# A change to a kernel

A Trainium2 kernel in raw Bass. Each change is traced through the code before it is run; then its result is given, and at the end why.

## The inputs

From the reference program:

~~~python
kernel_name = 'mk_seq_preln_d1_jaxref_r4_11a00e'
~~~

The reference program's inputs, by name, type and shape:

~~~text
L0_attn_x: float32 [2, 2048, 1024]
L0_attn_Wq_d: float32 [1024, 12]
L0_attn_bq_d: float32 [12]
L0_attn_W_qk: float32 [12, 128]
L0_attn_b_qk: float32 [128]
L0_attn_Wkv_d: float32 [1024, 4]
L0_attn_bkv_d: float32 [4]
L0_attn_Wv_u: float32 [4, 1024]
L0_attn_bv_u: float32 [1024]
L0_attn_Wo: float32 [1024, 1024]
L0_attn_bo: float32 [1024]
L0_ffn_lora_A: float32 [8, 16, 1024]
L0_ffn_lora_B: float32 [8, 1024, 16]
L0_ffn_W: float32 [1024, 1024]
L0_ffn_bias: float32 [1024]
L0_ffn_lora_weights: float32 [8]
~~~

## The kernel

This version passes the check below. Parts that the changes do not touch are left out, as marked.

~~~python
from contextlib import ExitStack
import concourse.bass as bass
from concourse import mybir
F32 = mybir.dt.float32
F32R = mybir.dt.float32r
BF16 = mybir.dt.bfloat16
I32 = mybir.dt.int32
ALU = mybir.AluOpType
ACT = mybir.ActivationFunctionType
AX = mybir.AxisListType
P = 128
N = 512
def build_block(nc, x, wq_d, bq_d, w_qk, b_qk, wkv_d, bkv_d, wv_u, bv_u, wo, bo,
                lora_a, lora_b, w_ffn, bias_ffn, lora_w, out):
    B, S, D = x.shape
    QL = wq_d.shape[1]
    L = wkv_d.shape[1]
    H = w_qk.shape[1] // L
    HD = wv_u.shape[1] // H
    NL, RANK = lora_a.shape[0], lora_a.shape[1]
    LORA_SCALE = 2.0
    EPS = 1e-5
    SCALE = L ** -0.5
    BOUND_LIMIT = 30.0
    T = B * S
    CHUNKS = T // N
    CB = S // N
    TT = N // P
    KT = S // P
    KB = D // P
    G4 = H // 4
    W5 = L + 1
    PARTS = 3
    ROWS = PARTS * W5
    QROW = 96
# ... lines 36 to 38 left out
    qd = nc.dram_tensor("q_parts", [H, ROWS, T], BF16, kind="Internal").ap()
    with ExitStack() as ctx:
        def sb(name, shape, dt):
            return ctx.enter_context(nc.sbuf_tensor(name, shape, dt))
        def sem(name):
            return ctx.enter_context(nc.semaphore(name))
        ps = ctx.enter_context(nc.psum_tensor("ps", [P, 8, N], F32))
        ident = sb("ident", [P, P], F32)
# ... lines 47 to 56 left out
        lora_bt = sb("lora_bt", [P, D], F32)
# ... lines 58 to 66 left out
        AREA = 2 * KB * D
        area_at = nc.sbuf_base
        area = sb("area", [P, AREA], F32)
        w_eff = nc.alloc_sbuf_tensor_at("w_eff", [P, 2, KB, D], F32R, offset=area_at)
# ... lines 71 to 75 left out
        CW = 3 * W5
# ... lines 77 to 79 left out
        probs = sb("probs", [P, 2, 4 * N], F32)
        q_parts = nc.alloc_sbuf_tensor_at("q_parts_sb", [P, 2, PARTS, N], BF16, offset=probs_at)
        lat = nc.alloc_sbuf_tensor_at("lat", [P, 2, N], F32, offset=probs_at + 4 * PARTS * N)
        down_part = nc.alloc_sbuf_tensor_at("down_part", [P, N], F32, offset=probs_at + 4 * (PARTS + 2) * N)
        part_b = nc.alloc_sbuf_tensor_at("part_b", [P, 2, N], BF16, offset=probs_at + 4 * (PARTS + 3) * N)
        part_f = sb("part_f", [P, 2, N], F32)
# ... lines 86 to 99 left out
        shift_min = sb("shift_min", [P, B + 1], F32)
        tight_f = sb("tight_f", [1, 1], F32)
        tight = sb("tight", [1, 1], I32)
# ... lines 103 to 105 left out
        w_stage = [y, xn]
# ... lines 107 to 126 left out
        v_set, v_ln, v_lat, v_shift, v_rec, v_hi = (sem(n) for n in ("v_set", "v_ln", "v_lat", "v_shift", "v_rec", "v_hi"))
        prep_ps = sem("prep_ps")
        prep_ok = sem("prep_ok")
# ... lines 130 to 134 left out
        down_done = sem("down_done")
        part_ready = sem("part_ready")
        spread_ps = sem("spread_ps")
# ... lines 138 to 144 left out
        p_own = sem("p_own")
        q_split = sem("q_split")
        q_stored = [sem("q_stored0"), sem("q_stored1")]
# ... lines 148 to 151 left out
        shift_split = sem("shift_split")
# ... lines 153 to 155 left out
        tight_ps = sem("tight_ps")
        tight_ok = sem("tight_ok")
# ... lines 158 to 163 left out
        m_split = sem("m_split")
        m_read = sem("m_read")
        m_stored = sem("m_stored")
        q_loaded = [sem("q_loaded0"), sem("q_loaded1")]
        s_ready = sem("s_ready")
        exp_done = sem("exp_done")
        pv_done = sem("pv_done")
# ... lines 171 to 184 left out
        W_IN = 6 * 16
        LORA_IN = (6 + KB) * 16
        PAIRS = 2 * KT
        UNITS = 2 * TT
        START = 2
        START_AT_2 = (t_moved, lat_ready, caug_ready, q_read, lat_split, caug_ps, q_ps, part_ready, spread_ps,
                      t_ready, ffn_moved, y_ready, proj_ready, o_back, ffn_ready)
        Q_STORES = 16 * PARTS
        SHIFTS = 16 * PARTS * CHUNKS
        SCORE_SLOTS = 3
        SUMS, SHARED = 6, 7
        TILE_STEPS = 2 + 3 * KB
        TURN_AT = 18 + 2 * TILE_STEPS
        TILE_AT = [18, 18 + TILE_STEPS, TURN_AT + 2, TURN_AT + 2 + TILE_STEPS]
        STORE_AT = [min(-(-(at + TILE_STEPS) // KT), G4 - 1) for at in TILE_AT]
        LOAD_AT = [min(g + 1, G4 - 1) for g in STORE_AT]
        PREP_LORA, PREP_VO, PREP_PART, PREP_BIAS, PREP_W = 2, 4, 6, 8, 10
        PREP_ALL = PREP_W + 2 * KB
        @block.sync
        def _(sp):
            for s in START_AT_2:
# ... lines 206 to 208 left out
            def first_tiles(half):
                for t in range(TT):
                    sp.dma_start(x_tiles[half][:, t, :], x_t[half * TT + t]).then_inc(x_in[half][t], 16)
# ... lines 212 to 225 left out
            def load_tiles(c, half):
                for t in range(TT):
                    sp.wait_ge(xn_ready, c * TT + t + 1)
                    sp.dma_start(x_tiles[half][:, t, :], x_t[(c + 2) * TT + t]).then_inc(x_in[half][t], 16)
            def store_q(c, slot):
                sp.wait_ge(q_split, c + 1)
                for k in range(PARTS):
                    sp.dma_start(qd[:, k * W5:k * W5 + L, bass.ds(c * N, N)], q_parts[:, slot, k, :]).then_inc(q_stored[slot], 16)
            for half in range(2):
                load_tiles(half, half)
# ... lines 236 to 239 left out
            def store_shifts(b):
                sp.wait_ge(shift_split, b + 1)
                for j in range(CB):
                    for k in range(PARTS):
                        sp.dma_start(qd[:, k * W5 + L, (b * CB + j) * N:(b * CB + j + 1) * N],
                                     shift_parts[32 * j:32 * j + H, k, :]).then_inc(shift_stored, 16)
            def load_q(c, g, slot, done):
                src = qd[bass.ds(g * 4, 4), :, bass.ds(c * N, N)].rearrange("h r n -> r h n")
                for j in range(PARTS):
                    sp.dma_start(q_in[32 * j:32 * j + ROWS, slot], src).then_inc(done, 16)
            for c in (CHUNKS - 4, CHUNKS - 3):
                store_q(c, c % 2)
            store_shifts(0)
            for c in (CHUNKS - 2, CHUNKS - 1):
                store_q(c, c % 2)
            for slot in range(2):
                sp.wait_ge(q_stored[slot], Q_STORES * (1 + CHUNKS // 2))
            sp.wait_ge(shift_stored, SHIFTS // 2)
            sp.wait_ge(q_zero, 1)
            load_q(0, 0, 0, q_loaded[0])
            store_shifts(1)
            sp.wait_ge(shift_stored, SHIFTS)
            sp.wait_ge(tight_ok, 1)
            with sp.If(sp.value_load(tight[:, :], min_val=0, max_val=1) < 1):
                with sp.Fori(0, CHUNKS) as c:
# ... lines 265 to 269 left out
                    for k in range(PARTS):
                        sp.dma_start(qd[:, k * W5 + L, bass.ds(c * N, N)], shift_parts[0:H, k, :]).then_inc(m_stored, 16)
                    sp.wait_ge(m_stored, PARTS * 16)
                    sp.sem_inc(m_stored, -PARTS * 16)
                sp.wait_ge(q_loaded[0], PARTS * 16)
                sp.sem_inc(q_loaded[0], -PARTS * 16)
                load_q(0, 0, 0, q_loaded[0])
            sp.wait_ge(t_ready, START + CHUNKS * KB)
            sp.dma_start(wv_in, wv_u).then_inc(lora_in, 16)
            for a in range(KB):
# ... lines 280 to 284 left out
            def load_w():
                for half in range(2):
                    sp.wait_ge(prep_ps, PREP_PART + half)
                    sp.dma_start(w_stage[half][:, :, :], w_ffn[half * 4 * P:(half + 1) * 4 * P, :]
                                 .rearrange("(a p) n -> p a n", p=P)).then_inc(stage_in[half], 16)
            def load_x(c, t, first):
                if first:
                    sp.wait_ge(prep_ps, PREP_W + KB - 1)
                else:
                    sp.wait_ge(out_done[t], c * 16)
                sp.dma_start(y[:, t, :], x_t[c * TT + t]).then_inc(x_back[t], 16)
            def store_out(p, t):
                sp.wait_ge(ffn_moved, START + (p * TT + t + 1) * 2)
                sp.dma_start(out_t[p * TT + t], y[:, t, :]).then_inc(out_done[t], 16)
            def beside_attention(c, first, last):
                for g in range(G4):
                    if not (first and g == 0):
                        sp.wait_ge(s_ready, PAIRS * (c * G4 + g))
                    if g < G4 - 1:
                        load_q(c, g + 1, (g + 1) % 2, q_loaded[(g + 1) % 2])
# ... lines 305 to 324 left out
        def _(pool):
            pool.memset(ident[:, :], 0.0).then_inc(pool_zero, 1)
            pool.wait_ge(pool_zero, 1)
            pool.affine_select(out=ident[:, :], in_=ident[:, :], compare_op=ALU.not_equal, fill=1.0, base=0,
                               pattern=[[-1, P]], channel_multiplier=1).then_inc(const_ok, 1)
            pool.memset(ones[:, :], 1.0).then_inc(const_ok, 1)
            pool.memset(w_down[:, :, :], 0.0).then_inc(const_ok, 1)
            pool.memset(spread[:, :], 0.0).then_inc(const_ok, 1)
            pool.memset(key_t[:, :], 0.0).then_inc(const_ok, 1)
            pool.memset(c_wide[:, :, :], 0.0).then_inc(const_ok, 1)
            pool.memset(q_in[:, :, :, :], 0.0).then_inc(q_zero, 1)
            with pool.Fori(0, CHUNKS // 2) as i:
                for slot in range(2):
                    cols = bass.ds((i * 2 + slot) * N, N)
                    rest, parts = part_f[:, 1, :], q_parts[:, slot]
                    pool.wait_ge(q_here[slot], 2)
                    pool.tensor_tensor(rest, q_f32[:, cols], parts[:, 0, :], ALU.subtract).then_inc(p_own, 1)
                    pool.wait_ge(p_own, 1)
                    pool.tensor_copy(parts[:, 1, :], rest).then_inc(p_own, 1)
                    pool.wait_ge(p_own, 2)
                    pool.tensor_tensor(parts[:, 2, :], rest, parts[:, 1, :], ALU.subtract).then_inc(p_own, 1)
                    pool.wait_ge(p_own, 3)
                    pool.sem_inc(q_here[slot], -2)
                    pool.sem_inc(p_own, -3)
                    pool.sem_inc(q_split, 1)
            pool.wait_ge(prep_ok, PREP_W)
            with pool.Fori(0, CHUNKS) as c:
                for t in range(TT):
                    pool.wait_ge(x_back[t], (c + 1) * 16)
                    pool.tensor_tensor(y[:, t, :], y[:, t, :], attn_bias[:, :], ALU.add).then_inc(xb_ready, 1)
                for t in range(TT):
                    pool.wait_ge(xn_ready, (CHUNKS + c) * TT + t + 1)
                    pool.tensor_tensor(y[:, t, :], y[:, t, :], ffn_bias[:, :], ALU.add).then_inc(yb_ready, 1)
        @block.scalar
        def _(act):
            act.sem_inc(down_done, KB)
            def normalise(c, slot, t):
                if t == 0:
                    act.wait_ge(norm_ready, c + 1)
                nc.scalar.activation(xn_tiles[slot][:, t, :], x_tiles[slot][:, t, :], ACT.Identity,
                                     bias=nw[:, slot, 2, t:t + 1], scale=nw[:, slot, 3, t:t + 1]).then_inc(xn_ready, 1)
            def move_turned(c, kb):
                act.wait_ge(t_ready, START + c * KB + kb + 1)
                act.wait_ge(down_done, c * KB + kb + 1)
                nc.scalar.activation(x_turned[:, kb, :], ps[:, kb % 4, :], ACT.Copy).then_inc(t_moved, 1)
            def move_latents(c, slot):
                act.wait_ge(lat_split, START + c - 1)
                act.wait_ge(spread_ps, START + c + 1)
                nc.scalar.activation(lat[:, slot, :], ps[:, 5, :], ACT.Identity, bias=down_bias[:, 0:1]
                                     ).then_inc(lat_ready, 1)
            def move_products(c, slot, rounds):
                act.wait_ge(caug_ps, START + c + 1)
                nc.scalar.activation(c_wide[:, bass.ds(c * TT, TT), CW:CW + W5],
                                     ps[:, 6, :].rearrange("p (t m) -> p t m", t=TT)[:, :, 0:W5], ACT.Copy
                                     ).then_inc(caug_ready, 1)
                act.wait_ge(q_stored[slot], Q_STORES * (rounds + 1))
                act.wait_ge(q_ps, START + c + 1)
                nc.scalar.activation(q_parts[:, slot, 0, :], ps[:, 7, :], ACT.Identity, bias=bqk_sb[:, 1:2], scale=SCALE
                                     ).then_inc(q_here[slot], 1)
                nc.scalar.activation(q_f32[:, bass.ds(c * N, N)], ps[:, 7, :], ACT.Identity, bias=bqk_sb[:, 1:2], scale=SCALE
                                     ).then_inc(q_here[slot], 1)
                nc.scalar.activation(q_abs[:, bass.ds(c, 1), :].rearrange("p a n -> p (a n)"), ps[:, 7, :], ACT.Abs,
                                     bias=bqk_sb[:, 1:2], scale=SCALE).then_inc(q_read, 1)
            def move_chunk(c, slot, rounds, first=False, last=False):
                for kb in range(KB):
                    move_turned(c, kb)
                    if kb == 1 and not first:
                        move_latents(c - 1, 1 - slot)
                    if kb == 4 and not first:
                        move_products(c - 1, 1 - slot, rounds)
                    if kb in (2, 3, 5, 6) and not last:
                        if kb == 2 and not first:
                            act.wait_ge(t_ready, START + c * KB)
                        normalise(c + 1, 1 - slot, (2, 3, 5, 6).index(kb))
                act.wait_ge(spread_ps, START + c)
                act.wait_ge(down_done, (c + 2) * KB)
                nc.scalar.activation(down_part[:, :], ps[:, 4, :], ACT.Copy).then_inc(part_ready, 1)
            for t in range(TT):
                normalise(0, 0, t)
            act.wait_ge(down_ok, 3)
            move_chunk(0, 0, 0, first=True)
            with act.Fori(0, CHUNKS // 2 - 1) as i:
                for half in range(2):
                    move_chunk(i * 2 + half + 1, 1 - half, i)
            move_chunk(CHUNKS - 1, 1, CHUNKS // 2 - 1, last=True)
            move_latents(CHUNKS - 1, 1)
            move_products(CHUNKS - 1, 1, CHUNKS // 2 - 1)
            act.wait_ge(tight_ok, 1)
            with act.If(act.value_load(tight[:, :], min_val=0, max_val=1) < 1):
                with act.Fori(0, CHUNKS) as c:
                    nc.scalar.activation(lat[:, 0, :], q_f32[:, bass.ds(c * N, N)], ACT.Abs).then_inc(m_abs, 1)
                    act.wait_ge(m_used, 1)
                    act.sem_inc(m_used, -1)
            def exps(c, first):
                for g in range(G4):
                    for kt in range(KT):
                        for pair in range(2):
                            i = 2 * kt + pair
                            act.wait_ge(s_ready, (c * G4 + g) * PAIRS + i + 1)
                            if pair == 0 and not (first and g == 0 and kt < 2):
                                act.wait_ge(pv_done, (c * G4 + g) * KT + kt - 1)
                            nc.scalar.activation(probs[:, kt % 2, bass.ts(pair, 2 * N)],
                                                 ps[:, 2 * (i % SCORE_SLOTS):2 * (i % SCORE_SLOTS) + 2, :]
                                                 .rearrange("p a n -> p (a n)"),
                                                 ACT.Exp).then_inc(exp_done, 1)
# ... lines 430 to 433 left out
        def _(pe):
            pe.wait_ge(w_in, W_IN)
            pe.wait_ge(const_ok, 6)
            pe.wait_ge(down_ok, 1)
            nc.tensor.matmul(ps[:, 7, 0:1], bias_row, ones[0:1, 0:1], start=True, stop=True).then_inc(bias_ps, 1)
            pe.wait_ge(down_ok, 3)
            def turn_x(c, slot, kb):
                if kb >= 4:
                    pe.wait_ge(t_moved, START + c * KB + kb - 3)
                for t in range(TT):
                    last = nc.tensor.transpose(ps[:, kb % 4, bass.ts(t, P)], xn_tiles[slot][:, t, bass.ts(kb, P)], ident[:, :])
                last.then_inc(t_ready, 1)
            def down(c, k):
                pe.wait_ge(t_moved, START + c * KB + k + 1)
                if k == 0:
                    pe.wait_ge(part_ready, START + c)
                i = k % 4
                nc.tensor.matmul(ps[32 * i:32 * i + 32, 4, :], w_down[:, k, :], x_turned[:, k, :], start=(k < 4), stop=(k >= 4)
                                 ).then_inc(down_done, 1)
            def sum_parts(c):
                if isinstance(c, int) and c == CHUNKS - 3:
                    pe.wait_ge(bound_w_ready, 1)
                if isinstance(c, int) and c == CHUNKS - 2:
                    pe.wait_ge(shift_split, 1)
                pe.wait_ge(part_ready, START + c + 1)
                pe.wait_ge(lat_ready, START + c)
                nc.tensor.matmul(ps[:, 5, :], spread[:, :], down_part[:, :], start=True, stop=True).then_inc(spread_ps, 1)
            def use_latents(c, slot):
                pe.wait_ge(lat_ready, START + c + 1)
                pe.wait_ge(caug_ready, START + c)
                for t in range(TT):
                    last = nc.tensor.transpose(ps[:, 6, bass.ts(t, P)], lat[:, slot, bass.ts(t, P)], ident[:, :])
                last.then_inc(caug_ps, 1)
                pe.wait_ge(q_read, START + c)
                nc.tensor.matmul(ps[:, 7, :], wqk_sb[QROW:QROW + QL, :], lat[QROW:QROW + QL, slot, :], start=True, stop=True
                                 ).then_inc(q_ps, 1)
            def largest(b):
                pe.wait_ge(c_max_ready, b + 1)
                nc.tensor.matmul(ps[:, 5, 0:1], sel_latent[:, :], c_maxb[:, b:b + 1], start=True, stop=True
                                 ).then_inc(bound_w_ps, 1)
            def bounds(b):
                pe.wait_ge(bound_w_ready, b + 1)
                for j in range(CB):
                    last = nc.tensor.matmul(ps[32 * j:32 * j + H, 5, :], bound_w[:, b, :], q_abs[:, b * CB + j, :],
                                            start=True, stop=True)
                last.then_inc(bound_ps, 1)
            def stage1(c, slot, first):
                pe.wait_ge(xn_ready, (c + 1) * TT)
                for kb in range(KB + 2):
                    if kb < KB:
                        turn_x(c, slot, kb)
                    if kb == 1 and not first:
                        sum_parts(c - 1)
                    if kb == 4 and not first:
                        use_latents(c - 1, 1 - slot)
                    if kb == 5 and isinstance(c, int) and c == CHUNKS - 3:
                        largest(0)
# ... lines 491 to 505 left out
            pe.wait_ge(min_ready, 1)
            nc.tensor.matmul(ps[0:1, 7, 0:P], shift_min[:, B:B + 1], ident[:, :], start=True, stop=True).then_inc(tight_ps, 1)
            pe.wait_ge(tight_ok, 1)
            with pe.If(pe.value_load(tight[:, :], min_val=0, max_val=1) < 1):
                for b in range(B):
                    with pe.Fori(b * CB, (b + 1) * CB) as c:
                        with pe.Fori(0, G4):
                            pe.wait_ge(m_loaded, PARTS * 16)
                            pe.sem_inc(m_loaded, -PARTS * 16)
                            for u in range(4 * TT):
# ... lines 516 to 526 left out
                        pe.sem_inc(m_abs, -1)
                        nc.tensor.matmul(ps[0:H, 6, :], bound_w[:, b, :], lat[:, 0, :], start=True, stop=False).then_inc(m_used, 1)
                        for t in range(TT):
                            last = nc.tensor.matmul(ps[0:H, 6, bass.ts(t, P)], row_max[:, t, :], ident[:, :],
                                                    start=False, stop=(t == TT - 1))
                        last.then_inc(m_sum_ps, 1)
                        pe.wait_ge(m_split, c + 1)
            def free_bank(m):
                pe.wait_ge(prep_ok, m)
            def turn_values():
                pe.wait_ge(lora_in, LORA_IN)
                for g in range(G4):
                    nc.tensor.transpose(ps[:, SHARED, bass.ts(g, L)], wv_in[:, bass.ts(g, P)], ident[0:L, 0:L])
                nc.tensor.transpose(ps[:, SHARED, G4 * L:G4 * L + G4], bv_rows, ident[0:G4, 0:G4]).then_inc(prep_ps, 1)
            def turn_lora(m):
                free_bank(m)
                for a in range(4):
                    last = nc.tensor.transpose(ps[:, SHARED, bass.ts(a, P)],
                                               lora_b_sb[:, (m - PREP_LORA) * 4 + a].rearrange("p n r -> p (n r)"), ident[:, :])
                last.then_inc(prep_ps, 1)
            def times_wo(m, weights, odd):
                half = m % 2
                if odd == 0:
                    free_bank(m)
                    pe.wait_ge(stage_in[half], 16)
                for g in range(odd, G4, 2):
                    i = g // 2
                    last = nc.tensor.matmul(ps[32 * i:32 * i + 32, SHARED, :], weights[:, g, :],
                                            w_stage[half][:, g // 2, bass.ts(g % 2, N)], start=(odd == 0), stop=(odd == 1))
                if odd == 1:
                    last.then_inc(prep_ps, 1)
            def sum_bias(m):
                free_bank(m)
                nc.tensor.matmul(ps[:, SHARED, :], ones[:, :], part_f[:, m % 2, :], start=True, stop=True
                                 ).then_inc(prep_ps, 1)
            def turn_w(k):
                m, kb, half = PREP_W + k, k % KB, k // KB
                free_bank(m)
                pe.wait_ge(stage_in[half], 32)
                if k == 4:
                    pe.wait_ge(o_normed, 1)
                for a in range(4):
                    nc.tensor.matmul(ps[:, SHARED, bass.ts(a, P)], w_stage[half][:, a, bass.ts(kb, P)], ident[:, :],
                                     start=(a == 0), stop=False)
            def add_lora(k):
                nc.tensor.matmul(ps[:, SHARED, :], lora_a_sb[:, bass.ts(k % KB, P)],
                                 lora_bt[:, bass.ts(k // KB, N)], start=False, stop=True).then_inc(prep_ps, 1)
            def prepare(g, kt):
                if g == 0 and kt == 3:
                    turn_values()
                if g == 0 and kt in (6, 9):
                    turn_lora(PREP_LORA + kt // 9)
                if g == 1 and kt % 2 == 0:
                    times_wo(PREP_VO + kt // 4, lv if kt < 8 else bv_wide, kt // 2 % 2)
                if g == 2 and kt in (4, 8):
                    sum_bias(PREP_BIAS + kt // 8)
                k, step = divmod((g - 3) * KT + kt, 5)
                if g >= 3 and step == 0:
                    turn_w(k)
                if g >= 3 and step == 2:
                    add_lora(k)
            def scores(c, b, g, kt, pair, first):
                i, at = 2 * kt + pair, 2 * ((2 * kt + pair) % SCORE_SLOTS)
                if i >= SCORE_SLOTS:
                    pe.wait_ge(exp_done, (c * G4 + g) * PAIRS + i - SCORE_SLOTS + 1)
                elif i < 2 and not (first and g == 0):
                    pe.wait_ge(exp_done, (c * G4 + g) * PAIRS - 1 + i)
                for h in (0, 1):
                    last = nc.tensor.matmul(ps[:, at + h, :], key_t[:, bass.ts(b * KT + kt, P)], q_in[:, g % 2, 2 * pair + h, :],
                                            start=True, stop=True)
                last.then_inc(s_ready, 1)
            def values(c, b, g, kt):
                at = CW - W5 * (g % 4)
                pe.wait_ge(exp_done, (c * G4 + g) * PAIRS + 2 * kt + 2)
                for h in range(4):
                    last = nc.tensor.matmul(ps[32 * h:32 * h + 32, SUMS, :], c_wide[:, b * KT + kt, at:at + 32],
                                            probs[:, kt % 2, bass.ts(h, N)], start=(kt == 0 and g % 4 == 0),
                                            stop=(kt == KT - 1 and g % 4 == 3))
                last.then_inc(pv_done, 1)
            def turn_o(c, half):
                pe.wait_ge(o_moved, 2 * c + half + 1)
                for t in range(TT):
                    last = nc.tensor.transpose(ps[:, SHARED, bass.ts(t, P)], o_sb[:, bass.ts(t, P)], ident[:, :])
                last.then_inc(o_turned, 1)
            THREE = ((0, 0), (0, 1), (1, 0))
            def turn_back(p):
                pe.wait_ge(o_normed, (p + 1) * 2)
                for t in range(TT):
                    last = nc.tensor.transpose(ps[:, SHARED, bass.ts(t, P)], o_q[:, t, :], ident[:, :])
                last.then_inc(o_back, 1)
            def project(p, t, n, bank):
                for i, (a, b) in enumerate(THREE):
                    last = nc.tensor.matmul(ps[:, bank, :], o_t[:, a, bass.ts(t, P)], w_vo[:, b, bass.ts(n, N)],
                                            start=(i == 0), stop=(i == 2))
                last.then_inc(proj_ready, 1)
            def turn_xn(p, t, u, bank):
                pe.wait_ge(xn_ready, (CHUNKS + p) * TT + t + 1)
                for a in range(4):
                    last = nc.tensor.transpose(ps[:, bank, bass.ts(a, P)], xn[:, t, bass.ts(4 * u + a, P)], ident[:, :])
                last.then_inc(t_ready, 1)
            def dense(p, t, half, kb, bank):
                for i, (a, b) in enumerate(THREE):
                    last = nc.tensor.matmul(ps[:, bank, :], xn_t[:, t % 2, a, kb, :], w_eff[:, b, kb, bass.ts(half, N)],
                                            start=(kb + i == 0), stop=(kb == KB - 1 and i == 2))
                if kb == KB - 1:
                    last.then_inc(ffn_ready, 1)
            def dense_beside(c, g, kt):
                p = c - 1
                if g == 0 and kt == 4:
                    turn_back(p)
                if g == 0 and 6 <= kt < 6 + 2 * TT:
                    t, n = divmod(kt - 6, 2)
                    if kt == 6:
                        pe.wait_ge(o_t_ready, p + 1)
                    else:
                        pe.wait_ge(y_ready, START + (p * TT + t) * 2 + n)
                    project(p, t, n, SHARED)
                for t in range(TT):
                    step = g * KT + kt - TILE_AT[t]
                    if step == 0:
                        if t == 2:
                            pe.wait_ge(o_normed, 2 * c + 1)
                        elif t:
                            pe.wait_ge(ffn_moved, START + (p * TT + t) * 2)
                        turn_xn(p, t, 0, SHARED)
                    elif step == 1:
                        pe.wait_ge(t_moved, START + CHUNKS * KB + (p * TT + t) * 2 + 1)
                        turn_xn(p, t, 1, SHARED)
                    elif 3 <= step < TILE_STEPS and step % 3 < 2:
                        half, kb = divmod((step - 3) // 3 * 2 + step % 3, KB)
                        if kb == 0 and half == 0:
                            pe.wait_ge(t_moved, START + CHUNKS * KB + (p * TT + t + 1) * 2)
                        elif kb == 0:
                            pe.wait_ge(ffn_moved, START + (p * TT + t) * 2 + 1)
                        dense(p, t, half, kb, SHARED)
            def attention(c, b, first):
                for g in range(G4):
                    pe.wait_ge(q_loaded[g % 2], (c * (G4 // 2) + g // 2 + 1) * 16 * PARTS)
                    for kt in range(KT):
                        for pair in range(2):
                            scores(c, b, g, kt, pair, first)
                        if kt == 0 and g:
                            values(c, b, g - 1, KT - 1)
                        elif kt:
                            if kt == 1 and g % 4 == 0 and not (first and g == 0):
                                pe.wait_ge(o_moved, 2 * c + g // 4)
                            values(c, b, g, kt - 1)
                        if kt == 2 and g == 0 and not first:
                            pe.wait_ge(ffn_moved, START + (c - 1) * TT * 2)
                            turn_o(c - 1, 1)
                        if first and kt == 3 and g == 4:
                            pe.wait_ge(prep_ok, PREP_W + 4)
                            turn_o(c, 0)
                        if not first and g * KT + kt == TURN_AT:
                            pe.wait_ge(ffn_moved, START + ((c - 1) * TT + 2) * 2)
                            turn_o(c, 0)
                        if first:
                            prepare(g, kt)
                        else:
                            dense_beside(c, g, kt)
                values(c, b, G4 - 1, KT - 1)
            attention(0, 0, True)
            pe.wait_ge(prep_ok, PREP_ALL)
            with pe.Fori(1, CB) as c:
                attention(c, 0, False)
            with pe.Fori(CB, CHUNKS) as c:
                attention(c, 1, False)
            p = CHUNKS - 1
            turn_o(p, 1)
            turn_back(p)
            pe.wait_ge(exp_done, CHUNKS * G4 * PAIRS)
            pe.wait_ge(o_t_ready, p + 1)
            def project_last(t):
                if t >= 2:
                    pe.wait_ge(y_ready, START + (p * TT + t - 1) * 2)
                for n in range(2):
                    project(p, t, n, 2 * (t % 2) + n)
            def turn_last(t):
                for u in range(2):
                    if t:
                        pe.wait_ge(t_moved, START + CHUNKS * KB + (p * TT + t - 1) * 2 + u + 1)
                    turn_xn(p, t, u, 4 + u)
# ... lines 709 to 724 left out
        def _(dve):
            class Chain:
                def __init__(self, s):
                    self.sem, self.n = s, 0
                def put(self, ins):
                    self.n += 1
                    ins.then_inc(self.sem, 1)
                def wait(self):
                    dve.wait_ge(self.sem, self.n)
                def then(self, ins):
                    self.put(ins)
                    self.wait()
                def end(self):
                    self.wait()
                    dve.sem_inc(self.sem, -self.n)
            def measure(ch, tile, t):
                for n in range(2):
                    ch.put(nc.vector.bn_stats(stats[:, t, n, :], tile[:, t, bass.ts(n, N)]))
# ... lines 743 to 757 left out
            def normalise(tiles=range(TT)):
                for t in tiles:
                    nc.vector.tensor_scalar(xn[:, t, :], y[:, t, :], mv[:, t, 0:1], nw[:, 0, 3, t:t + 1],
                                            ALU.subtract, ALU.mult).then_inc(xn_ready, 1)
            def split_shift(rows, bank, done, smallest=None, then=None):
                ch = Chain(v_shift)
                shift, shift_r = shift_f[0:rows, 0, :], shift_f[0:rows, 1, :]
                parts = shift_parts[0:rows]
                ch.then(nc.vector.tensor_scalar(shift, ps[0:rows, bank, :], -1.0, None, ALU.mult))
                if smallest is not None:
                    ch.then(nc.vector.tensor_reduce(smallest, shift, AX.X, ALU.min))
                if then:
                    then()
                ch.then(nc.vector.tensor_copy(parts[:, 0, :], shift))
                ch.then(nc.vector.tensor_tensor(shift_r, shift, parts[:, 0, :], ALU.subtract))
                ch.then(nc.vector.tensor_copy(parts[:, 1, :], shift_r))
                ch.end()
                nc.vector.tensor_tensor(parts[:, 2, :], shift_r, parts[:, 1, :], ALU.subtract).then_inc(done, 1)
            def split_three_pass(high, low, bank_part, moved):
                ch = Chain(v_hi)
                ch.then(nc.vector.tensor_copy(high, bank_part))
                ch.end()
                nc.vector.tensor_tensor(low, bank_part, high.bitcast(F32), ALU.subtract).then_inc(moved, 1)
            def statistics(rounds, half):
                ch = Chain(v_ln)
                for t in range(TT):
                    dve.wait_ge(x_in[half][t], rounds * 16)
                    measure(ch, x_tiles[half], t)
                deviations(ch, half)
                nc.vector.scalar_tensor_tensor(out=nw[:, half, 2, :], in0=mv[:, :, 0], scalar=-1.0, in1=nw[:, half, 3, :],
                                               op0=ALU.mult, op1=ALU.mult).then_inc(norm_ready, 1)
# ... lines 789 to 803 left out
            def largest(b):
                dve.wait_ge(lat_split, START + (b + 1) * CB)
                nc.vector.tensor_reduce(c_maxb[:, b:b + 1], c_max[:, bass.ts(b, CB)], AX.X, ALU.max).then_inc(c_max_ready, 1)
            def weigh(b):
                dve.wait_ge(bound_w_ps, b + 1)
                nc.vector.tensor_scalar(bound_w[:, b, :], head_of_row[:, :], ps[:, 5, 0:1], None, ALU.mult
                                        ).then_inc(bound_w_ready, 1)
            def both_smallest():
                nc.vector.tensor_reduce(shift_min[:, B:B + 1], shift_min[:, 0:B], AX.X, ALU.min).then_inc(min_ready, 1)
            statistics(1, 0)
            dve.wait_ge(const_ok, 6)
            ch = Chain(v_set)
            ch.put(nc.vector.memset(bias_row, 0.0))
# ... lines 817 to 858 left out
            weigh(1)
            dve.wait_ge(shift_split, 1)
            dve.wait_ge(shift_stored, SHIFTS // 2)
            dve.wait_ge(bound_ps, 2)
            split_shift(P, 5, shift_split, shift_min[:, 1:2], both_smallest)
            dve.wait_ge(tight_ps, 1)
            ch = Chain(v_set)
            ch.then(nc.vector.tensor_reduce(tight_f[:, :], ps[0:1, 7, 0:P], AX.X, ALU.min))
            ch.end()
            nc.vector.tensor_scalar(tight[:, :], tight_f[:, :], -BOUND_LIMIT, None, ALU.is_ge).then_inc(tight_ok, 1)
            dve.wait_ge(tight_ok, 1)
            with dve.If(dve.value_load(tight[:, :], min_val=0, max_val=1) < 1):
                dve.wait_ge(shift_stored, SHIFTS)
                with dve.Fori(0, CHUNKS) as c:
# ... lines 873 to 881 left out
                    split_shift(H, 6, m_split)
            dve.wait_ge(prep_ps, 1)
            nc.vector.tensor_copy(wvbv_t, ps[:, SHARED, 0:G4 * L + G4]).then_inc(prep_ok, 1)
            ch = Chain(v_set)
            ch.put(nc.vector.memset(lv[:, :, :], 0.0))
            ch.put(nc.vector.memset(bv_wide[:, :, :], 0.0))
            ch.wait()
            ch.end()
            dve.wait_ge(prep_ok, 1)
            for g in range(G4):
                for h in range(4):
                    at = 16 * (g % 2) + L * h
                    nc.vector.tensor_copy(lv[32 * h:32 * h + 32, g, at:at + L], wv_t[32 * h:32 * h + 32, g, :])
            nc.vector.tensor_copy(bv_wide[:, :, 0:1], bv_col.unsqueeze(2)).then_inc(prep_ok, 1)
            for half in range(2):
                m = PREP_LORA + half
                dve.wait_ge(prep_ps, m)
                nc.vector.tensor_scalar(lora_bt[:, bass.ts(half, N)], ps[:, SHARED, :], coef, LORA_SCALE,
                                        ALU.mult, ALU.mult).then_inc(prep_ok, 1)
            for half in range(2):
                m = PREP_VO + half
                dve.wait_ge(prep_ps, m)
                split_three_pass(w_vo[:, 0, bass.ts(half, N)], w_vo[:, 1, bass.ts(half, N)], ps[:, SHARED, :], prep_ok)
            for half in range(2):
                m = PREP_PART + half
                dve.wait_ge(prep_ps, m)
                nc.vector.tensor_copy(part_f[:, m % 2, :], ps[:, SHARED, :]).then_inc(prep_ok, 1)
            for half in range(2):
                m = PREP_BIAS + half
                dve.wait_ge(prep_ps, m)
                nc.vector.tensor_tensor(attn_bias[:, bass.ts(half, N)], ps[:, SHARED, :], attn_bias[:, bass.ts(half, N)],
                                        ALU.add).then_inc(prep_ok, 1)
            def move_w(k):
                m, kb, cols = PREP_W + k, k % KB, bass.ts(k // KB, N)
                dve.wait_ge(prep_ps, m)
                split_three_pass(w_eff[:, 0, kb, cols], w_eff[:, 1, kb, cols], ps[:, SHARED, :], prep_ok)
            def move_o(c, half, first=False):
                dve.wait_ge(pv_done, (c * 2 + half + 1) * 4 * KT)
                if not first:
                    dve.wait_ge(o_turned, c * 2 + half)
                nc.vector.tensor_copy(o_sb[:, :], ps[:, SUMS, :]).then_inc(o_moved, 1)
            def norm_o(c, half):
                dve.wait_ge(o_turned, c * 2 + half + 1)
                dve.wait_ge(o_back, START + c)
                turned = ps[:, SHARED, :].rearrange("p (t h m) -> p t h m", t=TT, h=4)[:, :, :, 0:4 * W5]
                turned = turned.rearrange("p t h (g d) -> p t h g d", d=W5)
                nc.vector.reciprocal(recip[:, :, :, :], turned[:, :, :, :, L]).then_inc(v_rec, 1)
                dve.wait_ge(v_rec, c * 2 + half + 1)
                for t in range(TT):
                    last = nc.vector.tensor_tensor(
                        o_q[:, t, 64 * half:64 * half + 64].rearrange("p (g h d) -> p h g d", h=4, d=L),
                        turned[:, t, :, :, 0:L], recip[:, t, :, :].unsqueeze(3).to_broadcast([P, 4, 4, L]), ALU.mult)
                last.then_inc(o_normed, 1)
            def split_o(p):
                dve.wait_ge(proj_ready, START + p * 2 * TT)
                dve.wait_ge(o_back, START + p + 1)
                split_three_pass(o_t[:, 0, :], o_t[:, 1, :], ps[:, SHARED, :], o_t_ready)
            def residual(p, t, banks, ch):
                dve.wait_ge(xb_ready, p * TT + t + 1)
                for n in range(2):
                    dve.wait_ge(proj_ready, START + (p * TT + t) * 2 + n + 1)
                    nc.vector.tensor_tensor(y[:, t, bass.ts(n, N)], ps[:, banks[n], :], y[:, t, bass.ts(n, N)], ALU.add
                                            ).then_inc(y_ready, 1)
                dve.wait_ge(y_ready, START + (p * TT + t + 1) * 2)
                measure(ch, y, t)
            def move_xn(p, t, banks):
                dve.wait_ge(ffn_ready, START + (p * TT + max(t - 1, 0)) * 2)
                for u in range(2):
                    dve.wait_ge(t_ready, START + CHUNKS * KB + (p * TT + t) * 2 + u + 1)
                    split_three_pass(xn_t[:, t % 2, 0, 4 * u:4 * u + 4, :].rearrange("p a n -> p (a n)"),
                                     xn_t[:, t % 2, 1, 4 * u:4 * u + 4, :].rearrange("p a n -> p (a n)"),
                                     ps[:, banks[u], :], t_moved)
            def add_dense(p, t, half, bank=SHARED):
                dve.wait_ge(yb_ready, p * TT + t + 1)
                dve.wait_ge(ffn_ready, START + (p * TT + t) * 2 + half + 1)
                nc.vector.tensor_tensor(y[:, t, bass.ts(half, N)], ps[:, bank, :], y[:, t, bass.ts(half, N)], ALU.add
                                        ).then_inc(ffn_moved, 1)
# ... lines 959 to 1001 left out
_INS = ["L0_attn_x", "L0_attn_Wq_d", "L0_attn_bq_d", "L0_attn_W_qk", "L0_attn_b_qk", "L0_attn_Wkv_d", "L0_attn_bkv_d",
        "L0_attn_Wv_u", "L0_attn_bv_u", "L0_attn_Wo", "L0_attn_bo", "L0_ffn_lora_A", "L0_ffn_lora_B", "L0_ffn_W",
        "L0_ffn_bias", "L0_ffn_lora_weights"]
def kernel(**inputs):
# ... lines 1006 to 1011 left out
    for name in _INS:
        a = _np.ascontiguousarray(inputs[name])
        arrays[f"in_{name}_dram"] = a
        args.append(nc.dram_tensor(f"in_{name}_dram", a.shape, _mybir.dt.from_np(a.dtype), kind="ExternalInput").ap())
    shape = inputs["L0_attn_x"].shape
    args.append(nc.dram_tensor("out_0_dram", shape, F32, kind="ExternalOutput").ap())
# ... lines 1018 to 1021 left out
~~~

## The check

Each version is built for the chip and then run in the instruction-level simulator with its race detector on. The run must end, and the outputs must be finite and agree with the reference within bounds. A version can fail by a data race, a semaphore race, a deadlock, NaN or inf, wrong values, a read of memory that it has not written, or a refusal by the build. The simulator fills memory that was never written with NaN and refuses most reads of bytes that still belong to an earlier tile.

## Change 1, to the kernel above

~~~diff
--- before.py
+++ after.py
@@ -164,6 +164,7 @@
         m_split = sem("m_split")
         m_read = sem("m_read")
         m_stored = sem("m_stored")
+        m_reloaded = sem("m_reloaded")
         q_loaded = [sem("q_loaded0"), sem("q_loaded1")]
         s_ready = sem("s_ready")
         exp_done = sem("exp_done")
@@ -199,7 +200,7 @@
         STORE_AT = [min(-(-(at + TILE_STEPS) // KT), G4 - 1) for at in TILE_AT]
         LOAD_AT = [min(g + 1, G4 - 1) for g in STORE_AT]
         PREP_LORA, PREP_VO, PREP_PART, PREP_BIAS, PREP_W = 2, 4, 6, 8, 10
-        PREP_ALL = PREP_W + 2 * KB
+        PREP_ALL = PREP_W + 4 * KB
         @block.sync
         def _(sp):
             for s in START_AT_2:
@@ -250,14 +251,15 @@
             for c in (CHUNKS - 4, CHUNKS - 3):
                 store_q(c, c % 2)
             store_shifts(0)
-            for c in (CHUNKS - 2, CHUNKS - 1):
-                store_q(c, c % 2)
-            for slot in range(2):
-                sp.wait_ge(q_stored[slot], Q_STORES * (1 + CHUNKS // 2))
+            sp.wait_ge(q_stored[0], Q_STORES * (CHUNKS // 2))
             sp.wait_ge(shift_stored, SHIFTS // 2)
             sp.wait_ge(q_zero, 1)
             load_q(0, 0, 0, q_loaded[0])
+            for c in (CHUNKS - 2, CHUNKS - 1):
+                store_q(c, c % 2)
             store_shifts(1)
+            for slot in range(2):
+                sp.wait_ge(q_stored[slot], Q_STORES * (1 + CHUNKS // 2))
             sp.wait_ge(shift_stored, SHIFTS)
             sp.wait_ge(tight_ok, 1)
             with sp.If(sp.value_load(tight[:, :], min_val=0, max_val=1) < 1):
@@ -272,8 +274,7 @@
                     sp.wait_ge(m_stored, PARTS * 16)
                     sp.sem_inc(m_stored, -PARTS * 16)
                 sp.wait_ge(q_loaded[0], PARTS * 16)
-                sp.sem_inc(q_loaded[0], -PARTS * 16)
-                load_q(0, 0, 0, q_loaded[0])
+                load_q(0, 0, 0, m_reloaded)
             sp.wait_ge(t_ready, START + CHUNKS * KB)
             sp.dma_start(wv_in, wv_u).then_inc(lora_in, 16)
             for a in range(KB):
@@ -289,7 +290,7 @@
                                  .rearrange("(a p) n -> p a n", p=P)).then_inc(stage_in[half], 16)
             def load_x(c, t, first):
                 if first:
-                    sp.wait_ge(prep_ps, PREP_W + KB - 1)
+                    sp.wait_ge(prep_ps, PREP_W + 2 * KB - 1)
                 else:
                     sp.wait_ge(out_done[t], c * 16)
                 sp.dma_start(y[:, t, :], x_t[c * TT + t]).then_inc(x_back[t], 16)
@@ -385,20 +386,23 @@
                                      ).then_inc(q_here[slot], 1)
                 nc.scalar.activation(q_abs[:, bass.ds(c, 1), :].rearrange("p a n -> p (a n)"), ps[:, 7, :], ACT.Abs,
                                      bias=bqk_sb[:, 1:2], scale=SCALE).then_inc(q_read, 1)
+            def move_parts(c):
+                act.wait_ge(spread_ps, START + c)
+                act.wait_ge(down_done, (c + 2) * KB)
+                nc.scalar.activation(down_part[:, :], ps[:, 4, :], ACT.Copy).then_inc(part_ready, 1)
             def move_chunk(c, slot, rounds, first=False, last=False):
                 for kb in range(KB):
                     move_turned(c, kb)
-                    if kb == 1 and not first:
+                    if kb == 0 and not first:
+                        move_parts(c - 1)
+                    if kb == 2 and not first:
                         move_latents(c - 1, 1 - slot)
-                    if kb == 4 and not first:
+                    if kb == 6 and not first:
                         move_products(c - 1, 1 - slot, rounds)
-                    if kb in (2, 3, 5, 6) and not last:
-                        if kb == 2 and not first:
+                    if kb in (1, 3, 4, 5) and not last:
+                        if kb == 1 and not first:
                             act.wait_ge(t_ready, START + c * KB)
-                        normalise(c + 1, 1 - slot, (2, 3, 5, 6).index(kb))
-                act.wait_ge(spread_ps, START + c)
-                act.wait_ge(down_done, (c + 2) * KB)
-                nc.scalar.activation(down_part[:, :], ps[:, 4, :], ACT.Copy).then_inc(part_ready, 1)
+                        normalise(c + 1, 1 - slot, (1, 3, 4, 5).index(kb))
             for t in range(TT):
                 normalise(0, 0, t)
             act.wait_ge(down_ok, 3)
@@ -407,6 +411,7 @@
                 for half in range(2):
                     move_chunk(i * 2 + half + 1, 1 - half, i)
             move_chunk(CHUNKS - 1, 1, CHUNKS // 2 - 1, last=True)
+            move_parts(CHUNKS - 1)
             move_latents(CHUNKS - 1, 1)
             move_products(CHUNKS - 1, 1, CHUNKS // 2 - 1)
             act.wait_ge(tight_ok, 1)
@@ -415,6 +420,8 @@
                     nc.scalar.activation(lat[:, 0, :], q_f32[:, bass.ds(c * N, N)], ACT.Abs).then_inc(m_abs, 1)
                     act.wait_ge(m_used, 1)
                     act.sem_inc(m_used, -1)
+            for slot in range(2):
+                act.wait_ge(q_stored[slot], Q_STORES * (1 + CHUNKS // 2))
             def exps(c, first):
                 for g in range(G4):
                     for kt in range(KT):
@@ -484,7 +491,7 @@
                         turn_x(c, slot, kb)
                     if kb == 1 and not first:
                         sum_parts(c - 1)
-                    if kb == 4 and not first:
+                    if kb == 5 and not first:
                         use_latents(c - 1, 1 - slot)
                     if kb == 5 and isinstance(c, int) and c == CHUNKS - 3:
                         largest(0)
@@ -531,6 +538,7 @@
                                                     start=False, stop=(t == TT - 1))
                         last.then_inc(m_sum_ps, 1)
                         pe.wait_ge(m_split, c + 1)
+                pe.wait_ge(m_reloaded, PARTS * 16)
             def free_bank(m):
                 pe.wait_ge(prep_ok, m)
             def turn_values():
@@ -560,22 +568,23 @@
                 nc.tensor.matmul(ps[:, SHARED, :], ones[:, :], part_f[:, m % 2, :], start=True, stop=True
                                  ).then_inc(prep_ps, 1)
             def turn_w(k):
-                m, kb, half = PREP_W + k, k % KB, k // KB
-                free_bank(m)
+                kb, half = k % KB, k // KB
+                free_bank(PREP_W + 2 * k)
                 pe.wait_ge(stage_in[half], 32)
                 if k == 4:
                     pe.wait_ge(o_normed, 1)
                 for a in range(4):
-                    nc.tensor.matmul(ps[:, SHARED, bass.ts(a, P)], w_stage[half][:, a, bass.ts(kb, P)], ident[:, :],
-                                     start=(a == 0), stop=False)
-            def add_lora(k):
+                    last = nc.tensor.transpose(ps[:, SHARED, bass.ts(a, P)], w_stage[half][:, a, bass.ts(kb, P)], ident[:, :])
+                last.then_inc(prep_ps, 1)
+            def lora_update(k):
+                free_bank(PREP_W + 2 * k + 1)
                 nc.tensor.matmul(ps[:, SHARED, :], lora_a_sb[:, bass.ts(k % KB, P)],
-                                 lora_bt[:, bass.ts(k // KB, N)], start=False, stop=True).then_inc(prep_ps, 1)
+                                 lora_bt[:, bass.ts(k // KB, N)], start=True, stop=True).then_inc(prep_ps, 1)
             def prepare(g, kt):
-                if g == 0 and kt == 3:
+                if g == 0 and kt == 7:
                     turn_values()
-                if g == 0 and kt in (6, 9):
-                    turn_lora(PREP_LORA + kt // 9)
+                if g == 0 and kt in (9, 12):
+                    turn_lora(PREP_LORA + kt // 12)
                 if g == 1 and kt % 2 == 0:
                     times_wo(PREP_VO + kt // 4, lv if kt < 8 else bv_wide, kt // 2 % 2)
                 if g == 2 and kt in (4, 8):
@@ -584,7 +593,7 @@
                 if g >= 3 and step == 0:
                     turn_w(k)
                 if g >= 3 and step == 2:
-                    add_lora(k)
+                    lora_update(k)
             def scores(c, b, g, kt, pair, first):
                 i, at = 2 * kt + pair, 2 * ((2 * kt + pair) % SCORE_SLOTS)
                 if i >= SCORE_SLOTS:
@@ -659,7 +668,8 @@
                         elif kb == 0:
                             pe.wait_ge(ffn_moved, START + (p * TT + t) * 2 + 1)
                         dense(p, t, half, kb, SHARED)
-            def attention(c, b, first):
+            def attention(c, b, b_before=None):
+                first = b_before is None
                 for g in range(G4):
                     pe.wait_ge(q_loaded[g % 2], (c * (G4 // 2) + g // 2 + 1) * 16 * PARTS)
                     for kt in range(KT):
@@ -667,6 +677,8 @@
                             scores(c, b, g, kt, pair, first)
                         if kt == 0 and g:
                             values(c, b, g - 1, KT - 1)
+                        elif kt == 0 and not first:
+                            values(c - 1, b_before, G4 - 1, KT - 1)
                         elif kt:
                             if kt == 1 and g % 4 == 0 and not (first and g == 0):
                                 pe.wait_ge(o_moved, 2 * c + g // 4)
@@ -675,7 +687,7 @@
                             pe.wait_ge(ffn_moved, START + (c - 1) * TT * 2)
                             turn_o(c - 1, 1)
                         if first and kt == 3 and g == 4:
-                            pe.wait_ge(prep_ok, PREP_W + 4)
+                            pe.wait_ge(prep_ok, PREP_W + 8)
                             turn_o(c, 0)
                         if not first and g * KT + kt == TURN_AT:
                             pe.wait_ge(ffn_moved, START + ((c - 1) * TT + 2) * 2)
@@ -684,13 +696,14 @@
                             prepare(g, kt)
                         else:
                             dense_beside(c, g, kt)
-                values(c, b, G4 - 1, KT - 1)
-            attention(0, 0, True)
+            attention(0, 0)
             pe.wait_ge(prep_ok, PREP_ALL)
             with pe.Fori(1, CB) as c:
-                attention(c, 0, False)
-            with pe.Fori(CB, CHUNKS) as c:
-                attention(c, 1, False)
+                attention(c, 0, 0)
+            attention(CB, 1, 0)
+            with pe.Fori(CB + 1, CHUNKS) as c:
+                attention(c, 1, 1)
+            values(CHUNKS - 1, B - 1, G4 - 1, KT - 1)
             p = CHUNKS - 1
             turn_o(p, 1)
             turn_back(p)
@@ -808,8 +821,13 @@
                 dve.wait_ge(bound_w_ps, b + 1)
                 nc.vector.tensor_scalar(bound_w[:, b, :], head_of_row[:, :], ps[:, 5, 0:1], None, ALU.mult
                                         ).then_inc(bound_w_ready, 1)
-            def both_smallest():
+            def judge():
                 nc.vector.tensor_reduce(shift_min[:, B:B + 1], shift_min[:, 0:B], AX.X, ALU.min).then_inc(min_ready, 1)
+                dve.wait_ge(tight_ps, 1)
+                ch = Chain(v_set)
+                ch.then(nc.vector.tensor_reduce(tight_f[:, :], ps[0:1, 7, 0:P], AX.X, ALU.min))
+                ch.end()
+                nc.vector.tensor_scalar(tight[:, :], tight_f[:, :], -BOUND_LIMIT, None, ALU.is_ge).then_inc(tight_ok, 1)
             statistics(1, 0)
             dve.wait_ge(const_ok, 6)
             ch = Chain(v_set)
@@ -860,12 +878,7 @@
             dve.wait_ge(shift_split, 1)
             dve.wait_ge(shift_stored, SHIFTS // 2)
             dve.wait_ge(bound_ps, 2)
-            split_shift(P, 5, shift_split, shift_min[:, 1:2], both_smallest)
-            dve.wait_ge(tight_ps, 1)
-            ch = Chain(v_set)
-            ch.then(nc.vector.tensor_reduce(tight_f[:, :], ps[0:1, 7, 0:P], AX.X, ALU.min))
-            ch.end()
-            nc.vector.tensor_scalar(tight[:, :], tight_f[:, :], -BOUND_LIMIT, None, ALU.is_ge).then_inc(tight_ok, 1)
+            split_shift(P, 5, shift_split, shift_min[:, 1:2], judge)
             dve.wait_ge(tight_ok, 1)
             with dve.If(dve.value_load(tight[:, :], min_val=0, max_val=1) < 1):
                 dve.wait_ge(shift_stored, SHIFTS)
@@ -912,9 +925,16 @@
                 nc.vector.tensor_tensor(attn_bias[:, bass.ts(half, N)], ps[:, SHARED, :], attn_bias[:, bass.ts(half, N)],
                                         ALU.add).then_inc(prep_ok, 1)
             def move_w(k):
-                m, kb, cols = PREP_W + k, k % KB, bass.ts(k // KB, N)
+                m, kb, cols = PREP_W + 2 * k, k % KB, bass.ts(k // KB, N)
+                base = part_f[:, k % 2, :]
                 dve.wait_ge(prep_ps, m)
-                split_three_pass(w_eff[:, 0, kb, cols], w_eff[:, 1, kb, cols], ps[:, SHARED, :], prep_ok)
+                nc.vector.tensor_copy(base, ps[:, SHARED, :]).then_inc(prep_ok, 1)
+                dve.wait_ge(prep_ok, m + 1)
+                dve.wait_ge(prep_ps, m + 1)
+                ch = Chain(v_set)
+                ch.then(nc.vector.tensor_tensor(base, ps[:, SHARED, :], base, ALU.add))
+                ch.end()
+                split_three_pass(w_eff[:, 0, kb, cols], w_eff[:, 1, kb, cols], base, prep_ok)
             def move_o(c, half, first=False):
                 dve.wait_ge(pv_done, (c * 2 + half + 1) * 4 * KT)
                 if not first:
~~~

### Trace

1. Hunks in order.
- New semaphore `m_reloaded`.
- `PREP_ALL` is now `PREP_W + 4 * KB`.
- sync: the first `load_q` is moved ahead of the last two `store_q` calls. The fallback reload signals `m_reloaded`, and the `load_x` threshold changes.
- scalar: `move_parts` is split out and moved to kb 0 of the next chunk. Latents go to kb 2, products to kb 6, normalises to 1, 3, 4, 5. Two `q_stored` waits precede `exps`.
- tensor: `use_latents` goes to kb 5, and a `m_reloaded` wait is added. `turn_w` and `lora_update` become two separate groups in bank 7. Some `prepare` times shift. The last `values` of a chunk is deferred into the next, and chunk CB is peeled.
- vector: the tight test moves inside `split_shift` as `judge`. `move_w` goes through `part_f`.

2. Sizes. The indexing fits B=2, CB=4, CHUNKS=8, KB=8, KT=16, G4=8, TT=4, L=4.

3. Early load. Does `load_q(0,0,0)` read finished DRAM? It reads columns 0:512. The slot-0 stores before it are chunks 0, 2 and 4. `move_products` waits `Q_STORES * (rounds + 1)` even at round 0, so the semaphore starts at one Q_STORES. After chunk 4 it is 4·48 = `Q_STORES * (CHUNKS // 2)`, and chunk 6 is not issued yet, so the wait is exact. The shift rows of batch 0 are covered by `SHIFTS // 2` = 192 = 12 DMAs, and the memset by `q_zero`. Stores of chunks 6 and 7 touch other columns.

4. Can sync block the producers there? It waits for the batch-0 shifts. `move_products(7)` needs `q_stored[1]` at 4·48, that is chunk 5, already issued. `move_products(6)` needs chunk 4. No cycle appears.

5. `probs` aliases `q_parts`, and q_loaded no longer proves that stores 6 and 7 have read it. The new scalar waits for `Q_STORES * (1 + CHUNKS // 2)` on both slots precede every `exps`. Those are the final totals, each meaning all data landed. Later `load_q` calls, and the fallback, follow the same waits on sync.

6. Fallback. Sync waits `q_loaded[0]` at 48, then reloads under `m_reloaded`. Tensor waits 48 on `m_reloaded` inside the same `If`, after its loops. q_loaded then counts cumulatively on either path, and `(c*4 + g//2 + 1)*48` holds.

7. `move_parts(c-1)` at kb 0 of chunk c. It waits spread_ps START+c-1 and down_done (c+1)*8, which is the initial 8 plus all of chunks 0..c-1. Every `down(c-1,*)` is issued before stage1(c), since the loop runs to KB+2. Tensor's `sum_parts(c-1)` at kb 1 waits part_ready START+c, which this move supplies. Scalar needs only turn 0 of chunk c first, and that is issued before. `down(c,0)` rewrites bank 4 only after part_ready START+c. For c=1: spread_ps 2, down_done 16, part_ready to 3. For c=4: spread_ps 5, down_done 40. The last, `move_parts(7)`, follows chunk 7 as before.

8. Latents and products. `move_latents(c-1)` at kb 2 needs spread_ps START+c from tensor kb 1. `use_latents(c-1)` at kb 5 needs lat_ready START+c, and turn 5 needs t_moved for kb 1 only. Scalar reaches kb 2 without needing turn 6. At kb 6 it needs turn 6, issued after `use_latents`, then caug_ps and q_ps, both issued. No cycle appears. `largest(0)`, also at kb 5, stands after `use_latents` in the text, so bank 5 has been read by then (lat_ready). `bounds(0)` is among the left-out lines of stage1.

9. Normalise at kb 1 now comes before `move_latents(c-1)`. It waits norm_ready c+2. If vector did split_latents(c-1) before the statistics of chunk c+1, a cycle would form. That loop is left out, so the question stays unresolved. The x tile itself does not block: its load waits on xn of chunk c-1, already made. The overwrite of xn_tiles is guarded by t_ready START+c*KB at kb 1.

10. `judge`. The only read of bank 5, the first operation, is waited on by `ch.then`, and so is the smallest. min_ready, then tensor's matmul, then tight_ps, then the reduce through `v_set` with its own wait and `end`, then tight_ok. Tensor has nothing before `min_ready` that waits on shift_split 2 in the printed lines. Scores may write banks 0-5 after tight_ok, when bank 5 is already read. Bank 7 was read before tight_ok. The remaining operations of split_shift touch shift_f and shift_parts only.

11. Preparation counts. Before W: prep_ps 9 and prep_ok 10. turn_w(0) waits 10 and makes prep_ps 10. The vector copy makes prep_ok 11. `lora_update(0)` waits 11 and makes prep_ps 11. Vector adds and splits, giving prep_ok 12, which turn_w(1) wants. For k=3: turn_w makes prep_ps 16, lora 17, and the end is prep_ok 18 = `PREP_W + 8`, the wait before turn_o at g=4, kt=3 (index 19, between step 2 of k=3 and k=4 at 20). For k=15: 40, 41 and prep_ok 42 = PREP_ALL. Each group has start and stop of its own, and bank 7 is freed between.

12. `load_x` overwrites y, which is w_stage[0], read by turn_w 0..7. turn_w(7) makes 24; the wait is 25, so those reads are complete. `12 // 12` and `9 // 12` give lora halves 1 and 0.

13. `part_f` as base. Its last earlier readers are the sum_bias matmuls, counts 8 and 9, complete before prep_ps 10. Copy to add is ordered by `dve.wait_ge(prep_ok, m + 1)`, add to split by `ch.end()`, and high to low by its own chain. Reuse of a half at k+2 follows prep_ps, which followed prep_ok of k. The add has one PSUM input, which is legal. The transposes take the operand order the matmuls had, as fp32 like `turn_xn` on xn; y's allocation line is not printed.

14. Deferred values. At c=1, g=0, kt=0, scores wait exp_done 255 and 256. `values(0,0,7,15)` waits (0+7)*32+32 = 256. Scalar's kt 0 exps need pv_done 127, which holds, and write probs slot 0 while the deferred matmuls read slot 1. The kt 1 exps need pv_done 128, the deferred one. At kt 1 tensor waits o_moved 2. `move_o(0,1)` waits pv_done 128, issued one kt before, so bank 6 is not restarted early. At c=4: `attention(CB, 1, 0)` uses b_before 0 for chunk 3, and `is None` correctly treats 0 as not first. c=5..7 use 1. The last `values(7,1,7,15)` precedes `turn_o(p, 1)`.

15. Weighing. No printed line gives a race, a miscount or a wrong operand. The riskiest new access is exps writing over q_parts, closed by `act.wait_ge(q_stored[slot], ...)`. The residual risks are the unseen vector loop order, where a deadlock would be the first failure, and the unseen place of `bounds(0)`. The forecast is a pass.

Verdict before the run: it passes the check (chance of passing: 80 in 100).

### Result

The version passed the check.

## Why change 1 passed

A near version failed with a data race:

~~~text
RaceCondition: Single-core race (core 0)
WRITE(probs) without proper synchronization with prior op READ(q_parts_sb_51) which is Pool instruction #36, but this WRITE is only synchronized with Pool instructions through #34.
Prior Instruction I-689 :  PL TensorTensor out=[dt.float32@part_f_set+512:[[1024, 128], [1, 512]]] in=[dt.float32@area_set:R[Pool_tmp_696][[16384, 128], [1, 512]], dt.bfloat16@q_parts_sb_51_set:[[3072, 128], [1, 512]]] op=AluOpType.subtract  update:S[p_own]++1
[cut]
~~~

From that version to this one:

~~~diff
--- before.py
+++ after.py
@@ -421,4 +421,6 @@
                     act.wait_ge(m_used, 1)
                     act.sem_inc(m_used, -1)
+            for slot in range(2):
+                act.wait_ge(q_stored[slot], Q_STORES * (1 + CHUNKS // 2))
             def exps(c, first):
                 for g in range(G4):
~~~

The weak place is `exps`, whose `probs` writes share bytes with `q_parts`. Before the change, the first `load_q` followed both final `q_stored` waits, so Tensor's wait on `q_loaded` carried to Scalar through `s_ready` that all stores had read `q_parts`. Now the only `q_stored` count that the load waits for is `q_stored[0]` at 4·48 = 192, and the stores of chunks 6 and 7 come after it. The score chain no longer covers Pool's last work.

The near version lacks only the two Scalar waits. Its message names `WRITE(probs)` against `READ(q_parts_sb_51)`, Pool #36, a subtract that increments `p_own`, with synchronization only through #34. Its output is `part_f` at +512, which is `rest`, and its bf16 input is `q_parts` with no offset, so it is Pool's first subtract on a slot, the one that reads `parts[:, 0, :]`, here of slot 0. The message does not name the chunk; chunk 6, the last one in slot 0, is likely.

The added waits ask each slot for 5·48 = 240: the initial 48 plus four stored chunks. The last store of a slot is issued only after `q_split` reaches its count, and Pool raises that after `pool.wait_ge(p_own, 3)`. So 240 on both slots means Pool has finished and every store's data has landed, the full count meaning this by the Trainium skill's page on DMA bandwidth and descriptors. The deciding rule comes from the code and the message: a write to an aliased buffer has to be ordered after every earlier reader and writer of the same bytes, here by a wait. Both slots are waited for, since `probs` covers both.

On a chip. No chip run of this version is shown, and a pass in the simulator leaves that open.

The trace in hindsight. Step 5 decided it: it saw that `q_loaded` no longer proves the last stores done and closed this with the new Scalar waits. It spoke of stores, while the near message names Pool's read; the same count covers both through `q_split`. Recounted: 192, 240, 255 and 256 for `exp_done`, 127 and 128 for `pv_done`, 18 and 42 for `prep_ok`, and 25 against 24 for `load_x` all hold. Steps 7 to 9 lean on left-out lines: where `down` is called, where `bounds(0)` stands and the Vector loop's order. The result settles for this run that step 9's feared cycle does not occur and that the place of `bounds(0)` raised no race.

To carry over. When a load or its semaphore is moved ahead of other stores, list every write that relied on it to prove an aliased buffer free, and check that each writer still waits for the last reader of every slot, compute engines as well as DMAs.
